# A change to a kernel

A Trainium2 kernel in raw Bass. Each change is traced through the code before it is run; then its result is given, and at the end why.

## The inputs

The reference program's inputs, by name, type and shape:

~~~text
x: float32 [32, 64, 128]
ctx_1024: float32 [32, 64, 128]
mask_1x1xSxS2_fk1: float32 [1, 1, 64, 64]
L0_attn_W_in: float32 [128, 2320]
L0_attn_conv_w: float32 [256, 4]
L0_attn_conv_b: float32 [256]
L0_attn_delta_param: float32 [16]
L0_attn_W_gate: float32 [128, 256]
L0_attn_norm_w: float32 [256]
L0_attn_W_out: float32 [256, 128]
L0_xattn_Wq: float32 [128, 128]
L0_xattn_bq: float32 [128]
L0_xattn_Wk: float32 [128, 128]
L0_xattn_bk: float32 [128]
L0_xattn_Wv: float32 [128, 128]
L0_xattn_bv: float32 [128]
L0_xattn_Wo: float32 [128, 128]
L0_xattn_bo: float32 [128]
L0_ffn_w_gate: float32 [16, 128]
L0_ffn_w1_e: float32 [16, 64, 128]
L0_ffn_w3_e: float32 [16, 64, 128]
L0_ffn_w2_e: float32 [16, 128, 64]
L0_ffn_w1_s: float32 [128, 128]
L0_ffn_w3_s: float32 [128, 128]
L0_ffn_w2_s: float32 [128, 128]
L1_attn_w_qkv: float32 [128, 384]
L1_attn_w_out: float32 [128, 128]
L1_attn_b_out: float32 [128]
L1_xattn_Wq: float32 [128, 128]
L1_xattn_Wkv: float32 [128, 256]
L1_xattn_Wout: float32 [128, 128]
L1_xattn_bout: float32 [128]
L1_ffn_proj_w: float32 [8, 128]
L1_ffn_proj_b: float32 [8]
L1_ffn_expert_bias: float32 [8]
L1_ffn_fc1_w: float32 [8, 256, 128]
L1_ffn_fc1_b: float32 [8, 256]
L1_ffn_fc2_w: float32 [8, 128, 256]
L1_ffn_fc2_b: float32 [8, 128]
L1_ffn_sh1_w: float32 [512, 128]
L1_ffn_sh1_b: float32 [512]
L1_ffn_sh2_w: float32 [128, 512]
L1_ffn_sh2_b: float32 [128]
~~~

## The kernel

This version passes the check below. Parts that the changes do not touch are left out, as marked.

~~~python
from contextlib import ExitStack
import concourse.bass as bass
from concourse import mybir
F32 = mybir.dt.float32
BF16 = mybir.dt.bfloat16
I32 = mybir.dt.int32
ALU = mybir.AluOpType
ACT = mybir.ActivationFunctionType
AX = mybir.AxisListType.X
P = 128
SEQ = 64
TOKENS = 2048
CHUNK = 512
NCH = TOKENS // CHUNK
TILES = CHUNK // P
SEQS = CHUNK // SEQ
# ... lines 17 to 23 left out
def _program(nc, ctx, dram, out, where_c, where_w):
# ... lines 25 to 28 left out
    bank = [ctx.enter_context(nc.psum_tensor(f"bank{k}", [P, 512], F32)) for k in range(8)]
# ... lines 30 to 33 left out
    w_sb = [sb(f"w{n}", [P, sum(k for _, k in w.values()) - (0 if n else skip0)]) for n, w in enumerate(where_w)]
# ... lines 35 to 55 left out
    s_resid = sem("resid_ready")
# ... lines 57 to 63 left out
    def wait(eng, s, value):
        if isinstance(value, int) and value <= 0:
            return
        eng.wait_ge(s, value + 1 if any(s is one_ahead for one_ahead in (s_x, s_lnv, s_cen, s_t1, s_zt)) else value)
# ... lines 68 to 74 left out
    def norm_pe_centre(pe, t):
        wait(pe, s_resid, t + 1)
# ... lines 77 to 80 left out
    def norm_act_square(act, t, centred=None):
        if centred is None:
            wait(act, s_resid, t + 1)
# ... lines 84 to 106 left out
    def is_last(c):
        return isinstance(c, int) and c == NCH - 1
    def run(eng, fronts, pres, tails, opening):
        hook = nothing
# ... lines 111 to 127 left out
    def fold_mean(n):
        at = sum(t[3] for t in to_centre[:n])
        return wmean[:, at:at + to_centre[n][3]]
# ... lines 131 to 136 left out
    def carve(start):
        at = [start]
        def take(n):
            at[0] += n
            assert at[0] <= 24624, at[0]
            return arena[:, at[0] - n:at[0]]
# ... lines 143 to 192 left out
    s_zt = sem("logits_stored")
# ... lines 194 to 243 left out
    sco = take(6 * P).rearrange("p (o n) -> p o n", o=6)
    win = take(8 * P).rearrange("p (w o n) -> p w o n", w=2, o=4)
    wmax = take(2 * P).rearrange("p (w n) -> p w n", w=2)
    wden = take(2 * P).rearrange("p (w n) -> p w n", w=2)
    winv3 = take(2 * P).rearrange("p (w n) -> p w n", w=2)
    wv = take(6 * CHUNK).rearrange("p (o n) -> p o n", o=6)
    wvs = take(3 * CHUNK).rearrange("p (o n) -> p o n", o=3)
    head_spread = const("head_spread").rearrange("p (k n) -> p k n", k=4)
    s_z3, s_q3, s_c3, s_qk, s_hs3 = (sem("kv_edges_zero"), sem("qkv_projected"), sem("qkv_copied"), sem("qk_products"),
                                            sem("head_sums"))
    s_wm, s_wx, s_we, s_ws, s_wi, s_wn, s_wa = (sem("window_max"), sem("window_less_max"), sem("window_exp"), sem("window_sum"),
                                                sem("window_inverse"), sem("window_weights"), sem("window_added"))
    s_sp, s_wv, s_wvs, s_po3 = (sem("weights_spread"), sem("weighted_values"), sem("value_pairs_added"),
                                      sem("windows_projected"))
    in_ab = const_sb[:, where_c["in_a"][0]:where_c["in_a"][0] + 2 * P].rearrange("p (w n) -> p w n", w=2)
    s_hs_read, s_wl, s_wb = sem("head_sums_read"), sem("window_log_sum"), sem("window_bounds")
    take = carve(6700)
    probT4 = [take(4 * CHUNK).rearrange("p (g b j q) -> p g b j q", g=4, b=2, j=4) for _ in range(2)]
    attn4 = [take(CHUNK), sb("attn4_odd", [P, CHUNK])[:]]
    maxT4 = [take(SEQ).bitcast(BF16) for _ in range(2)]
    take = carve(11840)
    q4 = take(CHUNK)
    qx4 = take(4 * CHUNK).rearrange("p (b j q) -> p b j q", b=SEQS, j=4)
    k4 = [ap.rearrange("p (b t) -> p b t", b=4) for ap in (take(4 * P), sb("k4_second", [P, 4 * P])[:], sb("k4_third", [P, 4 * P])[:])]
    kx4 = take(SEQS * 4 * P).rearrange("p (b j t) -> p b j t", b=SEQS, j=4)
    vx4_all = take(SEQS * 4 * P)
    vx4 = vx4_all.rearrange("p (b j g r) -> p b j g r", b=SEQS, j=4, g=4)
    xcat = take(2 * CHUNK).rearrange("p (b i t) -> p b i t", b=SEQS, i=2)
    max4_all = take(2 * SEQ)
    max4 = max4_all.bitcast(BF16).rearrange("p (i g r) -> p i g r", i=2, g=4)
    rden4 = rms_l[:, 0:P]
    rowmax4 = [sb(f"rowmax4_{i}", [P, 16]) for i in range(2)]
    ones128 = const("ones128").rearrange("p (j r) -> p j r", j=4)
    neg_head = const_bf("negative_head").rearrange("p (j t) -> p j t", j=4)
    eye32 = const_bf("eye32")
    late_key, early_query = (const_bf(n).rearrange("p (h t) -> p h t", h=2) for n in ("late_key", "early_query"))
    s_z4, s_xc, s_k4, s_q4, s_v4 = (sem("v4_zeros"), sem("ctx_and_x_side_by_side"), sem("k4_projected"), sem("q4_projected"),
                                    sem("v4_projected"))
    s_kx4, s_qc4, s_qx4, s_vx4 = sem("k4_copied_and_by_head"), sem("q4_copied"), sem("q4_by_head"), sem("v4_by_head")
    s_s4, s_mx4, s_mb4, s_tm4, s_mt4 = (sem("scores4"), sem("row_max4"), sem("row_max4_split"),
                                               sem("row_max4_turned"), sem("row_max4_copied"))
    s_t4, s_e4 = sem("scores4_by_key"), sem("exps4")
    s_pv4, s_rd4, s_o4, s_po4 = sem("pv4_ready"), sem("sum_inverse4"), sem("attn4_out"), sem("attn4_projected")
# ... lines 287 to 297 stand in the diff
        return slice(4 * (h % 2), 4 * (h % 2) + 4)
    zt = rms_l[:, P:2 * P].rearrange("p (k e) -> p k e", e=8)
    s_lg5 = sem("router5_logits")
    E5, CAP = 8, -(-(-(-TOKENS * 2 // 8) * 5) // 4)
    GELU_SET = 10
    take = carve(0)
    shared_x = take(TOKENS)
    act5 = [take(CHUNK) for _ in range(4)]
    combT5 = take(TOKENS // 2).bitcast(BF16)
    take = carve(6700)
    def small5(n, dt=F32):
        return take(n) if dt == F32 else take(-(-n // 2)).bitcast(BF16)
    def tiles5():
        return small5(P).rearrange("p (k e) -> p k e", e=E5)
    kw5, sg5, wt5, tmp5 = tiles5(), tiles5(), tiles5(), tiles5()
    eq5, ra5, rb5 = (small5(16 * 12).rearrange("p (k e) -> p k e", e=12) for _ in range(3))
    m85 = tiles5()
    tm5, ti5, tn5 = small5(16), small5(16), small5(16)
    cumA, cumB = small5(24 * 8).rearrange("p (k e) -> p k e", e=E5), small5(24 * 8).rearrange("p (k e) -> p k e", e=E5)
    ge5 = small5(P, BF16).rearrange("p (k e) -> p k e", e=E5)
    eqb, cumb = small5(P, BF16), small5(P, BF16)
    npart = small5(E5, BF16)
    bitf, room = small5(E5), small5(E5)
    biti, thr, cand, addi, nextc = (small5(E5).bitcast(I32) for _ in range(5))
    cpart5 = small5(16 * 24, BF16).rearrange("p (k i e) -> p k i e", k=16, i=3)
    b2p = small5(3 * P, BF16).rearrange("p (i n) -> p i n", i=3)
    b2r = small5(P)
    ones_bf, earlier_bf = const_bf("ones"), const_bf("earlier")
    sel8v = const_bf("sel8").rearrange("p (e n) -> p e n", e=E5)
    s_th5, s_r5, s_part, s_cnt = sem("router5_tanh"), sem("routing5_steps"), sem("partial_counts"), sem("counts")
    s_sf1, s_sge, s_sf2, s_shx = (sem("shared5_up"), sem("shared5_gelu"), sem("shared5_down"), sem("shared5_plus_x"))
    s_se, s_rk, s_tr5, s_ct5 = (sem("search_steps"), sem("ranks"), sem("weights5_turned"), sem("weights5_by_expert"))
    s_f1, s_ge, s_cb5, s_h5, s_f2 = (sem("up5_ready"), sem("gelu5_ready"), sem("weight5_spread"), sem("hidden5_ready"),
                                     sem("down5_issued"))
    s1v, f1v = w(5, "s1").rearrange("p (m n) -> p m n", m=4), w(5, "f1").rearrange("p (i n) -> p i n", i=16)
    s2v, f2v = w(5, "s2").rearrange("p (m n) -> p m n", m=4), w(5, "f2").rearrange("p (i n) -> p i n", i=16)
    SEARCH_OPS, PREP_OPS = 7, 12
    BITS = 30
    hid5 = [take(CHUNK) for _ in range(4)]
    AHEAD = 2
    AHEAD_EXPERTS = E5 * AHEAD
    out5 = [take(CHUNK) for _ in range(AHEAD_EXPERTS)]
    gelu_ahead = [take(CHUNK) for _ in range(8)]
# ... lines 341 to 373 left out
    def _(pool):
        def centre_weights():
            for n, (stage, name, first, many) in enumerate(to_centre):
# ... lines 377 to 439 left out
        def stage4():
            pool.wait_ge(s_const, 16)
            for h in range(HALVES):
                wait(pool, s_qc4, h + 1)
                wait(pool, s_t4, 4 * (2 * h - 2))
                q = half_tokens(q4, h % 2).rearrange("p (b q) -> p b q", b=4)
                for j in range(4):
                    pool.tensor_tensor(qx4[:, half_rows(h), j, :], q,
# ... lines 448 to 452 left out
    def _(act):
# ... lines 454 to 468 left out
        def front0(c, hook, nxt):
# ... lines 470 to 502 left out
            for m in range(2):
                wait(act, s_tr, 2 * c + m + 1)
                wait(act, s_y, 4 * c)
                for b in range(2):
                    r = slice(64 * b, 64 * b + 64)
# ... lines 508 to 530 left out
        def pre1(c, piece):
# ... lines 532 to 537 left out
            if piece == 1:
                wait(act, s_pv, 4 * c)
                for q, bk in enumerate((5, 0)):
                    wait(act, s_vp, 2 * c + q + 1)
                    for h2 in range(2):
                        for i in range(2):
                            r, o = slice(64 * h2, 64 * h2 + 64), 16 * i + 8 * h2
# ... lines 545 to 583 left out
        def tail1(c, part):
            if part == 1:
                norm_act_square(act, NCH + c)
            if part == 2:
                norm_act_rstd(act, NCH + c, load=is_last(c))
# ... lines 589 to 627 left out
        def pre3(c, piece):
            if piece == 0:
                for n, dst in enumerate((lq, lk[:, :, 2:2 + SEQ])):
# ... lines 631 to 639 left out
            if piece == 2:
                for n, (a, b) in enumerate(((0, 4), (4, 6))):
# ... lines 642 to 650 left out
                wait(act, s_ws, 2 * c + 2)
                wait(act, s_wn, c)
                act.activation(winv3, wden, ACT.Ln).then_inc(s_wl, 1)
                wait(act, s_wl, c + 1)
                act.activation(winv3, winv3, ACT.Exp, scale=-1.0).then_inc(s_wi, 1)
        def front3(c, hook, nxt):
            if is_first(c):
                load_set(act, EXP_LN_SET)
                act.wait_ge(s_z3, 2)
                pre3(0, 0)
                hook(0)
                hook(1)
                hook(2)
                for piece in range(1, 5):
                    pre3(0, piece)
            nxt(0)
            if not is_first(c):
                hook(1)
            nxt(2)
            nxt(1)
            nxt(3)
            if not is_first(c):
                hook(2)
            nxt(4)
        def tail3(c, part):
            if part == 1:
                norm_act_square(act, 3 * NCH + c)
            if part == 2:
                norm_act_rstd(act, 3 * NCH + c, load=False)
        def k_copy4(h):
            wait(act, s_k4, h + 1)
            wait(act, s_t4, 4 * (2 * h - 4))
            act.activation(k4[h % 3], bank[4][:].rearrange("p (b t) -> p b t", b=4), ACT.Copy).then_inc(s_kx4, 1)
        def k_by_head4(h):
            wait(act, s_kx4, 5 * h + 1)
            wait(act, s_s4, 2 * (2 * h - 2))
            for j in range(4):
                act.activation(kx4[:, half_rows(h), j, :], k4[h % 3], ACT.Copy, scale=const("inner")[:, j:j + 1])\
                   .then_inc(s_kx4, 1)
        def v_by_head4(h):
            wait(act, s_v4, h + 1)
            wait(act, s_pv4, 2 * h - 2)
            for j in range(4):
# ... lines 694 to 702 stand in the diff
            wait(act, s_tm4, k + 1)
            wait(act, s_t4, 4 * k - 4)
            act.activation(maxT4[k % 2], turned4, ACT.Copy).then_inc(s_mt4, 1)
        def opening4(piece):
            if piece == 3:
                k_copy4(0)
                k_by_head4(0)
        def stage4(hook):
            act.wait_ge(s_z4, 2)
# ... lines 712 to 731 stand in the diff
        def tail4(c, part):
            if part == 1:
                norm_act_square(act, 4 * NCH + c)
            if part == 2:
                norm_act_rstd(act, 4 * NCH + c, load=False)
        def shared5(c, hook):
            if c == 0:
                for part in range(4):
                    hook(part)
                load_set(act, GELU_SET)
            for n in range(4):
                wait(act, s_sf1, 4 * c + n + 1)
                wait(act, s_sf2, 4 * c + n - 3)
                act.activation(act5[n], bank[n][:], ACT.Gelu, bias=w(5, "sb1")[:, n:n + 1]).then_inc(s_sge, 1)
                if c == 0 and n == 0:
                    wait(act, s_zt, NCH)
                    act.wait_ge(s_pv4, 4 * NCH)
                    act.wait_ge(s_t4, 16 * NCH)
                    act.wait_ge(s_po4, NCH)
                    act.activation(sg5, zt, ACT.Tanh, scale=0.5).then_inc(s_th5, 1)
        def gelu_ahead5(m):
            wait(act, s_f1, m + 1)
            wait(act, s_fd, m - 7)
            act.activation(gelu_ahead[m % 8], up_bank(0, m)[:], ACT.Gelu, bias=w(5, "b1")[:, m % 16:m % 16 + 1]).then_inc(s_ge, 1)
        def out_ahead5(q):
            wait(act, s_fd, 2 * q + 2)
            act.activation(out5[q], bank[6 + q % 2][:], ACT.Copy).then_inc(s_eo, 1)
        def gelu_up5(c, i):
            wait(act, s_f1, 16 * c + i + 1)
            wait(act, s_h5, 16 * (c - AHEAD) + i - 3)
            act.activation(act5[i % 4], up_bank(c, i)[:], ACT.Gelu, bias=w(5, "b1")[:, i:i + 1]).then_inc(s_ge, 1)
        def weights_by_expert5():
            act.wait_ge(s_tr5, 1)
            for n in range(2):
                act.activation(combT5[0:24, 1024 * n:1024 * n + 1024], bank[4 + n][0:24, :].bitcast(BF16), ACT.Copy)\
                   .then_inc(s_ct5, 1)
        def experts5(c):
            for i in range(16):
                gelu_up5(c, i)
                if (c, i) in VAR_AT:
                    tail5(VAR_AT[c, i], 1)
                if (c, i - 1) in VAR_AT:
                    tail5(VAR_AT[c, i - 1], 2)
# ... lines 775 to 798 left out
    def _(dve):
        def setup_dve():
# ... lines 801 to 803 left out
            for n, ahead in enumerate((s_x, s_lnv, s_cen, s_t1, s_zt)):
# ... lines 805 to 824 left out
        def front0(c, hook, nxt):
# ... lines 826 to 872 left out
            if is_first(c):
# ... lines 874 to 876 left out
                for n, b in enumerate((w(3, "bo"), w(4, "bo"), w(5, "sb2"))):
# ... lines 878 to 882 left out
        def tail0(c, part):
            if part == 0:
# ... lines 885 to 890 left out
                dve.tensor_tensor(resid[:], resid[:], cols(c), ALU.add).then_inc(s_resid, 1)
# ... lines 892 to 954 left out
        def tail1(c, part):
            t = NCH + c
            if part == 0:
# ... lines 958 to 960 left out
                dve.scalar_tensor_tensor(out=resid[:], in0=bank[7][:], scalar=bcen[:, 0:1], in1=cols(c), op0=ALU.add,
                                         op1=ALU.add).then_inc(s_resid, 1)
# ... lines 963 to 1134 left out
        def tail2(c, part):
            t = 2 * NCH + c
            if part == 0:
# ... lines 1138 to 1140 left out
                dve.tensor_tensor(resid[:], bank[5][:], cols(c), ALU.add).then_inc(s_resid, 1)
            if part == 1:
                norm_dve_scale(dve, t, c)
        def pre3(c, piece):
# ... lines 1145 to 1152 left out
            if piece == 1:
                wait(dve, s_hs_read, 2 * c + 2)
                for n, a in enumerate((2, 0)):
                    dve.tensor_reduce(wmax[:, n], sco[:, a:a + 4, :].rearrange("p o n -> p n o"), AX, ALU.max).then_inc(s_wm, 1)
            if piece == 2:
                wait(dve, s_sp, 6 * c)
                for n, a in enumerate((2, 0)):
# ... lines 1160 to 1193 left out
        def tail3(c, part):
            t = 3 * NCH + c
            if part == 0:
                wait(dve, s_po3, c + 1)
                wait(dve, s_x, t)
                dve.scalar_tensor_tensor(out=resid[:].rearrange("p (k n) -> p k n", k=TILES),
                                         in0=const("windows").unsqueeze(1).to_broadcast([P, TILES, P]), scalar=bcen[:, 1:2],
                                         in1=bank[7][:].rearrange("p (k n) -> p k n", k=TILES), op0=ALU.mult, op1=ALU.add)\
                   .then_inc(s_resid, 1)
            if part == 1:
                norm_dve_scale(dve, t, c)
        def inputs4(h):
            wait(dve, s_v4, h - 1)
            wait(dve, s_x, 3 * NCH + h // 2 + 1)
            for i, src in enumerate((ctxT, xT)):
                dve.tensor_copy(xcat[:, half_rows(h), i, :], half_tokens(src, h).rearrange("p (b t) -> p b t", b=4))\
                   .then_inc(s_xc, 1)
        def q_copy4(h):
            wait(dve, s_q4, h + 1)
            wait(dve, s_s4, 2 * (2 * h - 2))
            wait(dve, s_qx4, 4 * (h - 1))
            dve.tensor_scalar(half_tokens(q4, h % 2), projected_q4[h][:, 0:HALF], 8.0 ** -0.5, None, ALU.mult).then_inc(s_qc4, 1)
        def maxima4(k, half):
            wait(dve, s_s4, 2 * k + half + 1)
            wait(dve, s_mb4, 2 * k - 2)
            for n in range(2):
                g = 2 * half + n
                dve.tensor_reduce(rowmax4[k % 2][:, 4 * g:4 * g + 4], bank[n][:].rearrange("p (j t) -> p j t", j=4), AX,
                                  ALU.max).then_inc(s_mx4, 1)
        def split4(k):
            high, low = max4[:, k % 2, :, 0:4], max4[:, k % 2, :, 4:8]
            top = rowmax4[k % 2][:].rearrange("p (g j) -> p g j", g=4)
            if k == 0:
                dve.wait_ge(s_z4, 2)
            wait(dve, s_mx4, 4 * k + 4)
            wait(dve, s_tm4, k - 1)
            dve.tensor_copy(high, top).then_inc(s_mb4, 1)
            wait(dve, s_mb4, 2 * k + 1)
            dve.tensor_tensor(low, top, high, ALU.subtract).then_inc(s_mb4, 1)
        def divided4(k):
            wait(dve, s_pv4, k + 1)
            wait(dve, s_o4, k)
            dve.reciprocal(rden4, bank[4][:, P:2 * P]).then_inc(s_rd4, 1)
            wait(dve, s_rd4, k + 1)
            wait(dve, s_po4, k // 4 - 1)
            dve.tensor_tensor(attn4[k // 4 % 2][:, (k % 4) * P:(k % 4 + 1) * P], bank[4][:, 0:P], rden4, ALU.mult).then_inc(s_o4, 1)
        def opening4(piece):
            if piece == 0:
                inputs4(0)
            if piece == 2:
                q_copy4(0)
            if piece == 3:
                inputs4(1)
        def stage4(hook):
            for i in range(PAIRS + 2):
                if i < PAIRS:
# ... lines 1250 to 1270 stand in the diff
        def tail4(c, part):
            t = 4 * NCH + c
            if part == 0:
                wait(dve, s_po4, c + 1)
                wait(dve, s_x, t)
                settled(dve)
                dve.scalar_tensor_tensor(out=resid[:], in0=bank[7][:], scalar=bcen[:, 2:3], in1=cols(c), op0=ALU.add,
                                         op1=ALU.add).then_inc(s_resid, 1)
            if part == 1:
                wait(dve, s_rstd, t + 1)
                dve.tensor_tensor(xs[:], resid[:], rstd[:], ALU.mult).then_inc(s_xs, 1)
                norm_dve_scale(dve, t, c)
            if part == 3:
                dve.wait_ge(s_w[5], 16)
                wait(dve, s_lg5, c + 1)
                z = zt[:, TILES * c:TILES * (c + 1), :] if isinstance(c, int) else zt[:, bass.ds(c * TILES, TILES), :]
                dve.tensor_tensor(z, bank[7][:, HALF:HALF + TILES * 8].rearrange("p (k e) -> p k e", e=8),
                                  w(5, "br").unsqueeze(1).to_broadcast([P, TILES, 8]), ALU.add).then_inc(s_zt, 1)
        def prepare5():
            n = [0]
            def step(ins, more=False):
                ins.then_inc(s_r5, 1)
                n[0] += 1
                if not more:
                    dve.wait_ge(s_r5, n[0])
            for t in (eq5, ra5, rb5, cumA, cumB):
                step(dve.memset(t, 0.0), more=True)
            step(dve.memset(bitf, float(1 << 29)), more=True)
            step(dve.memset(thr, 0), more=True)
            dve.memset(cand, 1 << 29).then_inc(s_se, 1)
            dve.wait_ge(s_fold, FOLD)
            step(dve.tensor_copy(b2p[0:24, 0, :], w(5, "b2")[0:24, :]))
            step(dve.tensor_tensor(b2r[0:24, :], w(5, "b2")[0:24, :], b2p[0:24, 0, :], ALU.subtract))
            step(dve.tensor_copy(b2p[0:24, 1, :], b2r[0:24, :]))
            step(dve.tensor_tensor(b2r[0:24, :], b2r[0:24, :], b2p[0:24, 1, :], ALU.subtract))
            step(dve.tensor_copy(b2p[0:24, 2, :], b2r[0:24, :]), more=True)
            assert n[0] == PREP_OPS
        def weights5():
            n = [0]
            def step(ins, more=False):
                ins.then_inc(s_r5, 1)
                n[0] += 1
                if not more:
# ... lines 1314 to 1453 left out
        def tail5(place, part):
            t, c = 5 * NCH + place, NORM_ORDER[place]
            if part == 0:
# ... lines 1457 to 1459 left out
                if c < AHEAD:
                    wait(dve, s_ca, E5 * c + E5)
                    wait(dve, s_cb6, (E5 + 1) * (c + 1))
                    dve.tensor_tensor(resid[:], bank[6][:], total, ALU.add).then_inc(s_resid, 1)
                else:
                    wait(dve, s_f2, 17 * (c - AHEAD) + 17)
                    dve.tensor_tensor(resid[:], bank[3][:], total, ALU.add).then_inc(s_resid, 1)
# ... lines 1467 to 1471 left out
    def _(pe):
        def setup_pe():
            pe.wait_ge(s_bc, 32)
            for h in range(NH):
                r = slice(64 * (h % 2), 64 * (h % 2) + 64)
# ... lines 1477 to 1591 left out
        def pre1(c, piece):
# ... lines 1593 to 1599 left out
            if piece == 1:
                wait(pe, s_cd, c + 1)
                for q, bk in enumerate((5, 0)):
# ... lines 1603 to 1694 left out
        def front2(c, hook, nxt):
# ... lines 1696 to 1702 left out
            for n in range(9 + 2):
# ... lines 1704 to 1722 left out
                if n >= 2:
                    if n == 2:
                        wait(pe, s_resid, 2 * NCH + c)
# ... lines 1726 to 1728 left out
                if n == 1:
                    wait(pe, s_ct, c + 1)
                    if not is_last(c):
                        wait(pe, s_rt, c + 1)
                if n == 2:
                    wait(pe, s_h, 9 * c + 2)
                    nxt(0)
                    if not is_last(c):
# ... lines 1737 to 1769 left out
        def front3(c, hook, nxt):
            if is_first(c):
                pe.wait_ge(s_sil, 9 * NCH)
                pe.wait_ge(s_up, 8 * NCH)
                pe.wait_ge(s_h, 9 * NCH)
                pe.wait_ge(s_w[3], 16)
                pre3(0, 0)
                hook(0)
                pe.wait_ge(s_resid, 3 * NCH)
                hook(1)
                pre3(0, 1)
                hook(2)
            nxt(0)
            if not is_first(c):
                hook(0)
            for n, o in enumerate((0, 1, 4, 5, 2, 3)):
                bk = (5, 0, 1)[n % 3]
                wgt = win[:, 1, o, :] if o < 2 else win[:, 0, o - 2, :]
                wait(pe, s_wn, c + 1)
                if n == 4:
                    wait(pe, s_wa, c + 1)
                if n < 3:
                    wait(pe, s_wv, 6 * c)
                else:
                    wait(pe, s_wv, 6 * c + n - 2)
                for k in range(TILES):
                    mm = pe.matmul(bank[bk][:, k * P:(k + 1) * P], head_spread[:, k, :], wgt, start=True, stop=True)
                mm.then_inc(s_sp, 1)
                if n == 2:
                    if not is_first(c):
                        hook(1)
                    nxt(1)
            if not is_first(c):
                hook(2)
        def tail3(c, part):
            t = 3 * NCH + c
            if part == 0:
                wait(pe, s_lnv, t)
                pe.matmul(bank[7][:], ident, cols(c), start=True, stop=False)
                for n in range(3):
                    wait(pe, s_wvs, 3 * c + n + 1)
                    mm = pe.matmul(bank[7][:], w(3, "wo"), wvs[:, n, :], start=False, stop=(n == 2))
                mm.then_inc(s_po3, 1)
            if part == 2:
                norm_pe_var(pe, t)
        def rows(g):
# ... lines 1816 to 1822 stand in the diff
                      start=True, stop=True).then_inc(s_k4, 1)
        def q_project4(h):
# ... lines 1825 to 1831 stand in the diff
            mm.then_inc(s_v4, 1)
        def scores4(k, half):
            groups, key_groups = (2 * half, 2 * half + 1), KEY_GROUPS[2 * half:2 * half + 2]
            b0, e0 = 2 * (k % 4), 2 * ((k - 1) % 2)
            if k < PAIRS:
                wait(pe, s_kx4, 5 * (k // 2) + 5)
                wait(pe, s_qc4, k // 2 + 1)
                wait(pe, s_mx4, 4 * k + 2 * half)
            if k > 0:
# ... lines 1841 to 1862 stand in the diff
                        o = 64 + 32 * h
                        pe.matmul(by_key[g][o:o + 32, :].rearrange("p (a q) -> p a q", q=SEQ), eye32[rows(g)],
                                  early_query[rows(g), h].unsqueeze(1).to_broadcast([32, 8, SEQ]), start=False, stop=True,
                                  skip_group_check=True)
            if k < PAIRS:
                for g in groups:
                    scored = bank[g % 2][:].rearrange("p (j t) -> p j t", j=4)
                    for b in range(2):
                        for h in range(2):
                            o = 64 * b + 32 * h
                            mm = pe.matmul(scored[o:o + 32, :, SEQ:], eye32[rows(g)],
                                           late_key[rows(g), h].unsqueeze(1).to_broadcast([32, 4, SEQ]), start=False, stop=True,
                                           skip_group_check=True)
                mm.then_inc(s_s4, 1)
        def less_max4(k):
            wait(pe, s_mt4, k + 1)
            for j in range(4):
                for g in KEY_GROUPS:
                    mm = pe.matmul(by_key[g][:].rearrange("p (b j q) -> p b j q", b=2, j=4)[:, :, j, :],
                                   neg_head[rows(g), j, :], maxT4[k % 2][rows(g), :].rearrange("p (b q) -> p b q", b=2),
                                   start=False, stop=True, skip_group_check=True)
                    if j == 3:
                        mm.then_inc(s_t4, 1)
        def turn4(k):
            wait(pe, s_mb4, 2 * k + 2)
            if k == 0:
                wait(pe, s_resid, 4 * NCH)
            if k == 1:
                wait(pe, s_lnv, 4 * NCH)
            if k % 2 == 0:
                wait(pe, s_qc4, min(k // 2 + 2, HALVES))
            if k in OUT_AT:
                wait(pe, s_resid, 4 * NCH + OUT_AT[k] + 1)
            if k in VAR_AT4:
                wait(pe, s_lnv, 4 * NCH + VAR_AT4[k] + 1)
            if k in LOGITS_AT:
                wait(pe, s_zt, LOGITS_AT[k] + 1)
            pe.transpose(turned4, max4[:, k % 2].rearrange("p g r -> p (g r)"), ident_bf).then_inc(s_tm4, 1)
        def pv4(k):
            wait(pe, s_e4, 4 * k + 4)
            wait(pe, s_o4, k)
            wait(pe, s_vx4, 4 * (k // 2) + 4)
            b0 = 2 * (k % 4)
            for b in range(2):
                for j in range(4):
                    for g in range(4):
                        pe.matmul(bank[4][32 * g:32 * g + 32, 64 * b:64 * b + 64], vx4[:, b0 + b, j, g, :],
                                  probT4[k % 2][:, g, b, j, :], start=(j == 0), stop=(j == 3))
            for j in range(4):
                for g in range(4):
                    mm = pe.matmul(bank[4][32 * g:32 * g + 32, P:2 * P].rearrange("p (b q) -> p b q", b=2), ones128[:, j, :],
                                   probT4[k % 2][:, g, :, j, :], start=(j == 0), stop=(j == 3))
            mm.then_inc(s_pv4, 1)
        def keep_warm(n):
            for _ in range(n):
                pe.matmul(by_key[1][:], ident_bf, const_bf("sel8")[:, 0:CHUNK], start=True, stop=True)
        def opening4(piece):
            if piece == 1:
                pe.wait_ge(s_w[4], 16)
                pe.wait_ge(s_c3, 3 * NCH)
                k_project4(0)
                q_project4(0)
        def stage4(hook):
            pe.wait_ge(s_wv, 6 * NCH)
            pe.wait_ge(s_hs_read, 2 * NCH)
            for i in range(PAIRS + 2):
                if i <= PAIRS:
# ... lines 1930 to 1942 stand in the diff
                    q_project4(i // 2 + 1)
                if i == 1:
                    hook(2)
                if i in OUT_AT:
# ... lines 1947 to 1975 stand in the diff
            if part == 3:
                pe.wait_ge(s_w[5], 16)
                wait(pe, s_xs, 2 * NCH + c + 1)
                wait(pe, s_zt, c)
                for k in range(TILES):
                    mm = pe.matmul(bank[7][:, HALF + 8 * k:HALF + 8 * k + 8], xs[:, k * P:(k + 1) * P], w(5, "wr"), start=True, stop=True)
                mm.then_inc(s_lg5, 1)
        def count(it):
            wait(pe, s_part, it + 1)
            pe.matmul(bank[5][:, 0:E5], ones_bf, npart, start=True, stop=True).then_inc(s_cnt, 1)
        def shared5(c, hook, it):
            for n in range(8):
                if n < 4:
                    wait(pe, s_sge, 4 * c + n - 3)
                    pe.matmul(bank[n][:], s1v[:, n, :], cols(c), start=True, stop=True).then_inc(s_sf1, 1)
                else:
                    if n == 4:
                        wait(pe, s_shx, c)
                    wait(pe, s_sge, 4 * c + n - 3)
                    pe.matmul(bank[4][:], s2v[:, n - 4, :], act5[n - 4], start=(n == 4), stop=(n == 7)).then_inc(s_sf2, 1)
                if c == 0 and n < 3:
                    hook(n + 1)
                if c >= SEARCH_FROM and n in COUNT_AT:
                    count(it + COUNT_AT.index(n))
        def up_ahead5(m):
            if m < 4:
                wait(pe, s_sge, 4 * NCH - 3 + m)
            else:
                wait(pe, s_ge, m - 3)
            pe.matmul(up_bank(0, m)[:], f1v[:, m % 16, :], cols(m // 16), start=True, stop=True).then_inc(s_f1, 1)
        def down_ahead5(q):
            if q == 0:
                wait(pe, s_zt, NCH)
                wait(pe, s_lnv, 5 * NCH)
            wait(pe, s_eo, q - 1)
            for half in range(2):
                m = 2 * q + half
                wait(pe, s_ge, m + 1)
                pe.matmul(bank[6 + q % 2][:], f2v[:, m % 16, :], gelu_ahead[m % 8], start=(half == 0), stop=(half == 1))\
                  .then_inc(s_fd, 1)
        def ranks5(part):
            if part == 0:
                pe.wait_ge(s_rk, 1)
# ... lines 2019 to 2057 left out
        def spread_ahead5(c, e):
            if c == 0 and e == 0:
                wait(pe, s_eo, AHEAD_EXPERTS)
            elif e == 0:
                wait(pe, s_resid, 5 * NCH + NORM_ORDER.index(c - 1) + 1)
# ... lines 2063 to 2071 left out
        def experts5(c):
            lag = 3
            for i in range(16 + lag):
# ... lines 2075 to 2085 left out
                if i == lag and c > AHEAD:
                    wait(pe, s_resid, 5 * NCH + NORM_ORDER.index(c - 1) + 1)
# ... lines 2088 to 2092 left out
        def stage5(hook):
# ... lines 2094 to 2096 left out
            pe.wait_ge(s_o4, 4 * NCH)
# ... lines 2098 to 2115 left out
def _layouts(np, a):
    B, S, D = a["x"].shape
# ... lines 2118 to 2121 left out
    def rows(v):
        return np.broadcast_to(np.ascontiguousarray(v).reshape(1, -1), (128, v.size))
# ... lines 2124 to 2143 left out
    w1 = dict(wbT=wbT, wcT=wcT, w_x=W_in[:, :di], w_dt=W_in[:, di + 2 * nh * ds:],
              delta=rows(a["L0_attn_delta_param"]), w_gate=wgp.reshape(D, -1), w_out=wop.reshape(128, -1),
# ... lines 2146 to 2159 left out
    w6 = dict(wr=a["L1_ffn_proj_w"].T, br=rows(a["L1_ffn_proj_b"]), be=rows(a["L1_ffn_expert_bias"]),
# ... lines 2161 to 2166 left out
def _constants(np):
# ... lines 2168 to 2194 left out
    at = np.arange(64)[None, None, :]
    out["late_key"] = np.where(at > 32 * half + r[:, None, None], -1e30, 0.0)
    out["early_query"] = np.where(32 * half + r[:, None, None] > at, -1e30, 0.0)
    out["ident_bf"] = np.eye(128)
    sel = np.zeros((128, 8, 128))
    for part in range(3):
# ... lines 2201 to 2204 left out
    for part in range(3):
# ... lines 2206 to 2225 left out
def _pack(np, parts):
    at, where = 0, {}
    for k, v in parts.items():
        where[k] = (at, v.shape[1])
        at += v.shape[1]
    return np.ascontiguousarray(np.concatenate(list(parts.values()), 1)), where
def kernel(**inputs):
# ... lines 2233 to 2240 left out
    for n, w in enumerate(weights):
# ... lines 2242 to 2250 left out
~~~

## The check

Each version is built for the chip and then run in the instruction-level simulator with its race detector on. The run must end, and the outputs must be finite and agree with the reference within bounds. A version can fail by a data race, a semaphore race, a deadlock, NaN or inf, wrong values, a read of memory that it has not written, or a refusal by the build. The simulator fills memory that was never written with NaN and refuses most reads of bytes that still belong to an earlier tile.

## Change 1, to the kernel above

~~~diff
--- before.py
+++ after.py
@@ -287,11 +287,11 @@
     turned4 = bank[7][:, 0:SEQ].bitcast(BF16)
     by_key = [bank[n] for n in (2, 3, 5, 6)]
     KEY_GROUPS = (2, 3, 0, 1)
-    projected_q4 = [bank[6], bank[5]] + [bank[7]] * (2 * NCH - 2)
+    projected_q4 = [bank[6]] + [bank[7]] * (2 * NCH - 1)
     PAIRS, HALVES = 4 * NCH, 2 * NCH
     HALF = CHUNK // 2
-    OUT_AT, VAR_AT4 = {7: 0, 11: 1, 15: 2}, {9: 0, 13: 1, 16: 2}
-    SCALE_AT4, LOGITS_AT = {10: 0, 14: 1, 16: 2}, {12: 0, 15: 1, 17: 2}
+    OUT_AT, VAR_AT4 = {5: 0, 9: 1, 13: 2}, {7: 0, 11: 1, 15: 2}
+    SCALE_AT4, LOGITS_AT = {8: 0, 12: 1, 16: 2}, {10: 0, 14: 1, 16: 2}
     def half_tokens(ap, h):
         return ap[:, h * HALF:(h + 1) * HALF]
     def half_rows(h):
@@ -694,9 +694,10 @@
                 act.activation(vx4[:, half_rows(h), j, :, 8 * j:8 * j + 8],
                                bank[4][:].rearrange("p (b g r) -> p b g r", b=4, g=4)[:, :, :, 8 * j:8 * j + 8],
                                ACT.Copy).then_inc(s_vx4, 1)
-        def exps4(k):
+        def exps4(k, pair):
             wait(act, s_pv4, k - 1)
-            for n, g in enumerate(KEY_GROUPS):
+            for n in (2 * pair, 2 * pair + 1):
+                g = KEY_GROUPS[n]
                 wait(act, s_t4, 4 * k + n + 1)
                 act.activation(probT4[k % 2][:, g].rearrange("p b j q -> p (b j q)"), by_key[g][:], ACT.Exp).then_inc(s_e4, 1)
         def maxima_copy4(k):
@@ -712,20 +713,21 @@
             hook(1)
             for i in range(PAIRS + 2):
                 h = i // 2 + 1 if i % 2 == 0 else i // 2
+                if 1 <= i <= PAIRS:
+                    maxima_copy4(i - 1)
+                    exps4(i - 1, 0)
                 if i % 2 == 0 and h < HALVES:
                     k_copy4(h)
                 if i % 2 and h < HALVES:
                     v_by_head4(h)
+                if 1 <= i <= PAIRS:
+                    exps4(i - 1, 1)
                 if i == 1:
                     hook(2)
                 if i in VAR_AT4:
                     tail4(VAR_AT4[i], 2)
                 if i in OUT_AT:
                     tail4(OUT_AT[i], 1)
-                if 1 <= i <= PAIRS:
-                    exps4(i - 1)
-                if i < PAIRS:
-                    maxima_copy4(i)
                 if i % 2 == 0 and h < HALVES:
                     k_by_head4(h)
             return lambda part: tail4(NCH - 1, part)
@@ -1250,21 +1252,21 @@
                     maxima4(i, 0)
                 if i == 0:
                     hook(0)
+                if i >= 2:
+                    divided4(i - 2)
+                if i == 2:
+                    hook(1)
+                if i in SCALE_AT4:
+                    tail4(SCALE_AT4[i], 1)
+                if i < PAIRS:
+                    maxima4(i, 1)
+                    split4(i)
                 if i % 2 == 0 and i // 2 + 1 < HALVES:
                     q_copy4(i // 2 + 1)
                 if i in LOGITS_AT:
                     tail4(LOGITS_AT[i], 3)
                 if i in OUT_AT:
                     tail4(OUT_AT[i], 0)
-                if i < PAIRS:
-                    maxima4(i, 1)
-                    split4(i)
-                if i >= 2:
-                    divided4(i - 2)
-                if i == 2:
-                    hook(1)
-                if i in SCALE_AT4:
-                    tail4(SCALE_AT4[i], 1)
                 if i % 2 and i // 2 + 2 < HALVES:
                     inputs4(i // 2 + 2)
             return lambda part: tail4(NCH - 1, part)
@@ -1816,7 +1818,7 @@
             return slice(32 * g, 32 * g + 32)
         def k_project4(h):
             wait(pe, s_xc, 2 * h + 2)
-            wait(pe, s_o4, 2 * h - 4)
+            wait(pe, s_o4, 2 * h - 3)
             wait(pe, s_vx4, 4 * (h - 1))
             wait(pe, s_kx4, 5 * h - 4)
             pe.matmul(bank[4][:], w(4, "wk"), xcat[:, half_rows(h)].rearrange("p b i t -> p (b i t)"),
@@ -1825,7 +1827,7 @@
             pe.matmul(projected_q4[h][:, 0:HALF], w(4, "wq"), half_tokens(xT, h), start=True, stop=True).then_inc(s_q4, 1)
         def v_project4(h):
             wait(pe, s_kx4, 5 * min(h + 1, HALVES - 1) + 1)
-            wait(pe, s_o4, 2 * h - 1)
+            wait(pe, s_o4, 2 * h)
             for b in range(4):
                 mm = pe.matmul(bank[4][:, b * P:(b + 1) * P], xcat[:, 4 * (h % 2) + b].rearrange("p i t -> p (i t)"),
                                w(4, "wv"), start=True, stop=True)
@@ -1841,22 +1843,20 @@
                 wait(pe, s_kx4, 5 * ((k - 1) // 2) + 1)
                 wait(pe, s_qx4, 4 * ((k - 1) // 2) + 4)
                 wait(pe, s_e4, 4 * (k - 1) - 2 + 2 * half)
-            for part in range(2):
-                at = slice(SEQ * part, SEQ * part + SEQ)
-                if k < PAIRS:
-                    for g in groups:
-                        scored = bank[g % 2][:].rearrange("p (j t) -> p j t", j=4)
-                        for b in range(2):
-                            q = (b0 + b) * SEQ
-                            pe.matmul(scored[64 * b:64 * b + 64, :, at], q4[rows(g), q:q + SEQ], kx4[rows(g), b0 + b, :, at],
-                                      start=(part == 0), stop=True, skip_group_check=(part == 1))
-                if k > 0:
+            if k < PAIRS:
+                for g in groups:
+                    for b in range(2):
+                        q = (b0 + b) * SEQ
+                        pe.matmul(bank[g % 2][64 * b:64 * b + 64, :], q4[rows(g), q:q + SEQ],
+                                  kx4[rows(g), b0 + b].rearrange("p j t -> p (j t)"), start=True, stop=True)
+            if k > 0:
+                for b in range(2):
                     for g in key_groups:
                         for h in range(2):
                             o = slice(64 * h, 64 * h + 64)
-                            pe.matmul(by_key[g][o, 256 * part:256 * part + 256], k4[(k - 1) // 2 % 3][rows(g), e0 + part, o],
-                                      qx4[rows(g), 2 * ((k - 1) % 4) + part].rearrange("p j q -> p (j q)"),
-                                      start=(part == 0), stop=True, skip_group_check=(part == 1))
+                            pe.matmul(by_key[g][o, 256 * b:256 * b + 256], k4[(k - 1) // 2 % 3][rows(g), e0 + b, o],
+                                      qx4[rows(g), 2 * ((k - 1) % 4) + b].rearrange("p j q -> p (j q)"),
+                                      start=(b == 0), stop=True, skip_group_check=(b == 1))
             if k > 0:
                 for h in range(2):
                     for g in key_groups:
@@ -1930,13 +1930,27 @@
                     scores4(i, 0)
                 if i == 0:
                     hook(0)
+                if 1 <= i <= PAIRS:
+                    turn4(i - 1)
+                if i >= 2:
+                    if i % 2:
+                        wait(pe, s_kx4, 5 * min(i // 2 + 1, HALVES - 1) + 1)
+                    else:
+                        wait(pe, s_vx4, 4 * (i // 2))
+                    pv4(i - 2)
+                else:
+                    keep_warm(6)
+                if i <= PAIRS:
+                    scores4(i, 1)
+                if 1 <= i <= PAIRS:
+                    less_max4(i - 1)
                 if i % 2 == 0 and i // 2 + 1 < HALVES:
                     k_project4(i // 2 + 1)
                 if i % 2 and i // 2 < HALVES:
                     v_project4(i // 2)
                 wait(pe, s_mt4, min(i, PAIRS))
                 if i == 0:
-                    wait(pe, s_qc4, 1)
+                    wait(pe, s_resid, 4 * NCH)
                 if i in LOGITS_AT:
                     tail4(LOGITS_AT[i], 3)
                 if i % 2 == 0 and i // 2 + 1 < HALVES:
@@ -1947,29 +1961,13 @@
                     tail4(OUT_AT[i], 0)
                 if i in VAR_AT4:
                     tail4(VAR_AT4[i], 2)
-                if i == 0:
-                    keep_warm(6)
-                if i <= PAIRS:
-                    scores4(i, 1)
-                if 1 <= i <= PAIRS:
-                    less_max4(i - 1)
-                if i >= 2:
-                    if i % 2 == 0:
-                        wait(pe, s_kx4, 5 * min(i // 2 + 1, HALVES - 1) + 1)
-                    else:
-                        wait(pe, s_vx4, min(4 * (i // 2) + 4, 4 * HALVES))
-                    pv4(i - 2)
-                if i == 0:
-                    keep_warm(6)
-                if i < PAIRS:
-                    turn4(i)
             return lambda part: tail4(NCH - 1, part)
         def tail4(c, part):
             t = 4 * NCH + c
             if part == 0:
                 wait(pe, s_o4, 4 * c + 4)
                 wait(pe, s_lnv, t)
-                wait(pe, s_zt, c if c > 1 else 0)
+                wait(pe, s_zt, NCH - 1 if is_last(c) else 0)
                 pe.matmul(bank[7][:], w(4, "wo"), attn4[c % 2], start=True, stop=True).then_inc(s_po4, 1)
             if part == 2:
                 norm_pe_var(pe, t)
~~~

### Trace

1. The hunks in order.
 - Constants: `projected_q4[1]` moves from bank 5 to bank 7. OUT becomes {5,9,13}, VAR {7,11,15}, SCALE {8,12,16}, LOGITS {10,14,16}.
 - ACT: `exps4` is split into two pairs. Copy and exps for pair i-1 now come early in trip i.
 - DVE: `divided4`, hook(1) and SCALE move before `maxima4(i, 1)`, and `q_copy4`, LOGITS and OUT move after `split4`.
 - PE waits: `k_project4` now waits s_o4 at 2h-3, and `v_project4` at 2h.
 - `scores4`: one 512-wide matmul per (g, b) into bank 0 or 1. The key part loops over b.
 - PE loop: `turn4(i-1)`, `pv4(i-2)` or `keep_warm`, `scores4(i,1)` and `less_max4(i-1)` now precede the projections. The i=0 wait becomes s_resid 4*NCH.
 - `tail4` part 0: the s_zt wait remains for the last chunk only.

2. Does the wider score matmul compute the same thing? The output is `bank[g % 2][64 * b:64 * b + 64, :]`, 512 fp32, which is exactly one bank. The moving operand is `kx4[rows(g), b0 + b]` as (j t), 4*128 = 512 columns, the same (j t) order that `maxima4` reads. start=True clears only the quadrants written, and b=0 and b=1 own different quadrants. The late-key matmul later adds with start=False on set bits. In the key half, b=0 starts and b=1 fills columns whose bits are clear, as `part` did. Each bank takes one row group g between waits, because groups 0 and 2 are separated by `wait(pe, s_mx4, 4 * k + 2 * half)`. The values are the same.

3. Trip 0. PE: `scores4(0,0)`, hook(0) into bank 7, `keep_warm` into bank 3, then `scores4(0,1)`, which needs s_mx4 2 from `maxima4(0,0)`. `k_project4(1)` needs s_xc 4 (`inputs4(1)` in the opening) and s_kx4 1. Then comes s_resid 4*NCH, then `q_project4(1)` into bank 7. DVE does maxima(0,0), hook(0), maxima(0,1), split, `q_copy4(1)`. The residual needs only s_po3 from PE hook(0), so there is no cycle. Could q(1) overwrite bank 7 while tail3 reads it? The s_resid wait closes that. `keep_warm` writes bank 3 before that wait, but the tail3 sum is in bank 7. Stage entry waits for s_wv and s_hs_read, and the opening for s_c3; the stage 3 lines naming every reader of bank 3 are left out.

4. Trip 1. `turn4(0)` waits s_mb4 2, s_resid, and s_qc4 min(0+2, 8) = 2, so `q_copy4(1)` has read bank 7. `keep_warm` writes bank 3 in front of `scores4(1,1)`, which restarts group 1 there with start=True. Exps of pair 0 wait for s_t4, raised later on PE. `scores4(1,0)` uses banks 5 and 6; bank 6 held q(0), read by s_qc4 1. `less_max4(0)` has s_mt4 1 from the first ACT action of trip 1. `v_project4(0)` needs s_kx4 6, and `k_copy4(1)` ran in ACT trip 0. Hook(2) writes the variance to bank 7 after `wait(pe, s_mt4, min(i, PAIRS))` = 1, and `turn4(1)` waits s_lnv.

5. Bank 4 in general.
 - Even i: `pv4(i-2)` waits s_vx4 4*(i/2), the copies of the v_project of trip i-1. `k_project4(i/2+1)` waits s_o4 2(i/2+1)-3 = i-1, which is divided(i-2), the pv4 just issued.
 - Odd i: `pv4` waits s_kx4 5*min(i//2+1, 7)+1, the copy of the last k. `v_project4((i-1)/2)` waits s_o4 i-1.
 - i=2: o4 1, vx4 4. i=5: kx4 16, o4 4. i=15: kx4 36, o4 14. i=16: vx4 32. i=17: pv4(15) needs o4 15.
 
 DVE reaches `divided4(i-2)` after only `maxima4(i,0)`, whose scores PE issued first in the trip. Each reuse is ordered.

6. Could the split exps form a cycle? ACT trip i: copy(i-1) needs `turn4(i-1)`, which needs split(i-1) from the previous DVE trip. exps(i-1,0) need `less_max4(i-1)`, behind `scores4(i,1)`, which waits s_e4 4(i-1), all exps through i-2 from ACT trip i-1. `pv4(i-2)` needs the same count. `v_by_head4` sits between the exp pairs and needs v_project, whose s_o4 wait needs nothing from ACT trip i. `scores4(i+1,0)` needs s_e4 4i-2, the first pair only, and those are banks 5 and 6 as KEY_GROUPS orders them. There is no cycle.

7. Does the exps move expose a buffer that the old ACT order protected? Formerly `exps4(0)` followed hook(2), so pv4(0) implied the last stage 3 rstd was finished. Now `rden4`, in `rms_l[:, 0:P]`, could be written before that rstd ends. The norm body is left out. However, `zt` in `rms_l[:, P:2 * P]` is filled chunk by chunk and kept to stage 5 while tail4 norms keep running, and rden4 was also written around them. A full-width norm temporary there would already destroy zt, so the visible use argues against overlap. Any use confined to stage 3 cannot be seen.

8. Bank 7 across the schedule. OUT, then turn: i=5 tail0, `turn4(5)` in trip 6 waits s_resid 4*NCH+1; 9 and 13 alike. VAR 7, 11, 15: `turn4(7)`, (11), (15) wait s_lnv. LOGITS at 10 shares the trip with `q_project4(6)`, columns 256 up against 0:256. Could DVE read during the PE write? DVE reads q first, after s_q4, which follows the logits matmuls, so both are written. `turn4(10)` waits s_qc4 7 and s_zt 1. i=14 has no q_project, and `turn4(14)` waits s_zt 2. LOGITS 2 at 16 has no turn after it, and the last tail0 waits s_zt NCH-1 = 3. For c=2 at i=13 the dropped wait is covered by `turn4(10)`, since logits 1 come only at 14. Each q_project follows the s_mt4 i wait.

9. Tail data. PE OUT 0 at i=5 needs s_o4 4 = divided(3), DVE trip 5. SCALE 0 at 8 needs rstd from ACT trip 7. OUT 1 at 9 overwrites resid after SCALE 0. OUT 2 at 13 follows SCALE 1 at 12. xs: logits 0 (DVE 10, waits s_lg5) precede SCALE 1 (12), logits 1 (14) precede SCALE 2 (16). In DVE trip 16 SCALE 2 precedes LOGITS 2, so PE s_xs is met. `q_project4(1)` read cols(0) long before trip 8. attn4[0] is rewritten by divided(8) after s_po4 1.

10. Remaining reuses. `q_copy4(h)` waits s_s4 4h-4, pairs through 2h-3, and s_qx4. Pool's qx4 waits s_t4 for the same pairs: h=2 needs 8, raised in trip 2, wanted by `scores4(5)`. `k_by_head4(2)` at i=2 waits s_s4 4, met. probT4 waits s_pv4 k-1, from PE trip k. max4 waits s_tm4 k-1. The body of `settled(dve)` is left out. At the end pv4(15) waits s_e4 64, so banks 2, 3, 5 and 6 are read before stage 5.

11. No fault was found. The riskiest new access is `q_project4(1)` in bank 7, between the stage 3 residual and the first transpose. It is closed by `wait(pe, s_resid, 4 * NCH)` before it and s_qc4 2 in `turn4(0)` after it. The residual doubt is an ordering hidden in the omitted norm lines. The forecast is a pass.

Verdict before the run: it passes the check (chance of passing: 86 in 100).

### Result

The version passed the check. It also gave the right result on a Trainium2 chip.

## Why change 1 passed

A near version failed with a data race:

~~~text
PsumBankConflict: PSUM bank conflict (core 0): DVE READ(bank5) and the earlier PE WRITE(bank5) both use PSUM bank 5, partitions 0-31, and nothing orders them: the earlier instruction is PE instruction #1736 and engine DVE is only synchronized with PE instructions through #1727.
Prior Instruction I-6733 :  PE Matmult out=[dt.float32@bank5_set+256:[[512, 64], [1, 256]]] in=[dt.float32@sb_arena_set+1588544:[[24624, 32], [1, 256]], dt.float32@sb_arena_set+1590464:[[24624, 32], [1, 64]]] start_tensor_calc=False stop_tensor_calc=True tile_size=(32, 64) tile_position=(64, 0) 
[cut]
~~~

From that version to this one:

~~~diff
--- before.py
+++ after.py
@@ -288,5 +288,5 @@
     by_key = [bank[n] for n in (2, 3, 5, 6)]
     KEY_GROUPS = (2, 3, 0, 1)
-    projected_q4 = [bank[6], bank[5]] + [bank[7]] * (2 * NCH - 2)
+    projected_q4 = [bank[6]] + [bank[7]] * (2 * NCH - 1)
     PAIRS, HALVES = 4 * NCH, 2 * NCH
     HALF = CHUNK // 2
@@ -1950,4 +1950,6 @@
                     v_project4(i // 2)
                 wait(pe, s_mt4, min(i, PAIRS))
+                if i == 0:
+                    wait(pe, s_resid, 4 * NCH)
                 if i in LOGITS_AT:
                     tail4(LOGITS_AT[i], 3)
~~~

The weakest place is `q_project4(1)` in trip 0, whose result stays in PSUM until `q_copy4(1)` on DVE has read it. The code decides this. PE's first wait for that read is in `turn4(0)`: s_qc4 at `min(k // 2 + 2, HALVES)` = 2. After change 1, `turn4(0)` runs in trip 1, behind `scores4(1, 0)`, which itself asks only s_qc4 1.

`scores4(1, 0)` writes groups 2 and 3, banks 5 and 6. With `projected_q4[1] = bank[5]`, it reaches bank 5 with no wait for `q_copy4(1)`. The message fits: an offset of 256, start false and tile_position (64, 0) match the b = 1 product of group 2, `by_key[2]`. The DVE reader is not printed; it is likely `q_copy4(1)`.

In the starting kernel bank 5 was safe, because `turn4(i)` closed trip 0 and its s_qc4 2 wait came before `scores4(1, 0)`.

`[bank[6]] + [bank[7]] * (2 * NCH - 1)` moves the projection to bank 7, where the next writer is `turn4(0)`, behind that wait. Bank 7 still holds the stage 3 sum, so `wait(pe, s_resid, 4 * NCH)` must come before `q_project4(1)`. Bank 7 without that wait was not run. The PSUM skill page says two engines on one bank and quadrant at once collide.

The trace in hindsight. The forecast was right. Steps 3 and 4 decided it: s_resid before `q_project4(1)`, and s_qc4 2 in `turn4(0)` before bank 7 is overwritten. Step 4 also had `scores4(1,0)` using banks 5 and 6, but did not say why bank 5 could no longer hold the projection. Step 7, on `rms_l`, argued from visible use around a left-out norm body. Step 3's readers of bank 3, step 4's variance write to bank 7 and step 10's `settled` also rested on unprinted lines. The simulator pass settles that the race detector met no unordered access there in its run; the chip run shows a right result, not that every ordering is proven.

To carry over. When a software-pipelined loop moves a call that carries a wait to a later trip, list the writers now issued before it and check that none reuses a PSUM bank whose last read only that wait covered; if the buffer changes bank, check the new bank's previous reader too.
